# A change to a kernel

A Trainium2 kernel in raw Bass for eight cores. Each change is traced through the code before it is run; then its result is given, and at the end why.

## The inputs

From the reference program:

~~~python
kernel_name = 'mk_adaln_d1_jaxref_2048_075c8a'
~~~

The reference program's inputs, by name, type and shape, before any split over the cores:

~~~text
L0_attn_x: float32 [4, 2048, 2048]
L0_attn_wq: float32 [2048, 2048]
L0_attn_wk: float32 [2048, 2048]
L0_attn_wv: float32 [2048, 2048]
L0_attn_wo: float32 [2048, 2048]
L0_ffn_w1: float32 [8192, 2048]
L0_ffn_w2: float32 [8192, 2048]
L0_ffn_w3: float32 [2048, 8192]
L0_c: float32 [4, 2048]
L0_wmod: float32 [2048, 12288]
~~~

## The kernel

This version passes the check below. Parts that the changes do not touch are left out, as marked.

~~~python
import math
from contextlib import ExitStack
import numpy as np
import concourse.bass as bass
import concourse.mybir as mybir
from concourse.bass_utils import run_bass_kernel_spmd
F32 = mybir.dt.float32
BF16 = mybir.dt.bfloat16
AF = mybir.ActivationFunctionType
ALU = mybir.AluOpType
AX = mybir.AxisListType
B, T, D, NH, HD = 4, 2048, 2048, 16, 128
DFF = 8192
NKC = D // 128
NFC = DFF // 128
OWN = 1024
NTT = OWN // 128
SCALE_S = 1.0 / math.sqrt(HD)
MAGIC = 12582912.0
MODV = (2, 4, 3, 5)
TWO_PI = 2.0 * math.pi
CW1 = float(np.float32(TWO_PI))
# ... lines 23 to 25 left out
PI_HALF = float(np.float32(math.pi / 2))
PI_HALF_LO = float(np.float64(math.pi / 2) - np.float64(np.float32(math.pi / 2)))
PI_F = float(np.float32(math.pi))
NU = NH * NTT
# ... lines 30 to 56 left out
ITEMS = []
# ... lines 58 to 65 left out
INDEX = {it: n for n, it in enumerate(ITEMS)}
FREED = []
for n, it in enumerate(ITEMS):
    FREED.append(n // 2 + 1)
DONE = {it: n + 1 for it, n in INDEX.items()}
ROPE_ORDER = [n for n, it in enumerate(ITEMS) if it[0] in "KQ"]
ROPED = {ITEMS[n]: m for m, n in enumerate(ROPE_ORDER)}
PIECES = [("k", 0), ("q", 0)]
# ... lines 74 to 77 left out
PIECE = {pc: n for n, pc in enumerate(PIECES)}
def piece_item(n):
    kind, i = PIECES[n]
    return {"k": ("K", i, 3), "q": ("Q", i, 1), "m": ("M", i // 2, 0)}[kind]
def piece_done(n):
    return DONE[piece_item(n)]
UNIT_OF = {it: u for u in range(NU) for it in unit_items(u) if it}
PIECES_AT = {u: [n for n in range(5, len(PIECES))
                 if UNIT_OF.get(piece_item(n - 5), -1) + 1 == u] for u in range(NU)}
NABS = 128
def build(nc):
    x_d = nc.dram_tensor("x", [T, D], F32, kind="ExternalInput").ap()
    cvec_d = nc.dram_tensor("cvec", [128, NKC], F32, kind="ExternalInput").ap()
    pos_d = nc.dram_tensor("pos", [1, T], F32, kind="ExternalInput").ap()
    wmc_d = nc.dram_tensor("wmc", [8, 128, NKC, 512], F32, kind="ExternalInput").ap()
    wmr_d = nc.dram_tensor("wmr", [D, 4 * D], F32, kind="ExternalInput").ap()
    wq_d = nc.dram_tensor("wq", [NH, 128, NKC, 128], F32, kind="ExternalInput").ap()
    wk_d = nc.dram_tensor("wk", [NH, 128, NKC, 128], F32, kind="ExternalInput").ap()
    wv_d = nc.dram_tensor("wv", [4, 128, NKC, 512], F32, kind="ExternalInput").ap()
    wo_d = nc.dram_tensor("wo", [4, 128, NKC, 512], F32, kind="ExternalInput").ap()
    w1_d = nc.dram_tensor("w1", [NFC, 128, NKC * 128], F32, kind="ExternalInput").ap()
    w2_d = nc.dram_tensor("w2", [NFC, 128, NKC * 128], F32, kind="ExternalInput").ap()
    w3_d = nc.dram_tensor("w3", [4 * 16, 128, 4 * 512], F32, kind="ExternalInput").ap()
    out_d = nc.dram_tensor("out", [OWN, D], F32, kind="ExternalOutput").ap()
    y_d = nc.dram_tensor("yspill", [NH, 128, OWN], BF16, kind="Internal").ap()
    x2_d = nc.dram_tensor("x2spill", [OWN, D], F32, kind="Internal").ap()
    row_d = nc.dram_tensor("modrow", [4, D], F32, kind="Internal").ap()
# ... lines 105 to 109 left out
    def sb(name, shape, dtype, kb):
        return nc.alloc_sbuf_tensor_at(name, shape, dtype, offset=base + int(kb * 1024)).ap()
    idf = sb("idf", [128, 128], F32, 0)
    onf = sb("onf", [128, 128], F32, 0.5)
# ... lines 114 to 120 left out
    cst = sb("cst", [128, 4], F32, 4.09375)
    st = sb("st", [128, 24], F32, 4.125)
    mv = sb("mv", [128, 4], F32, 4.25)
# ... lines 124 to 128 left out
    tk = sb("tk", [128, 16], F32, 4.4375)
# ... lines 130 to 159 left out
    xres = sb("xres", [128, 2 * 2048], F32, 97)
    atmp = sb("atmp", [128, 1024], F32, 129)
    h2b = [sb("h2a", [128, 2048], F32, 181), sb("h2b", [128, 2048], F32, 69)]
    qtb = [sb("qta", [128, 2048], BF16, 77), sb("qtb", [128, 2048], BF16, 197)]
    gab = sb("gab", [128, 2048], F32, 189)
    cbb = sb("cbb", [128, 2048], F32, 165)
    sbb = sb("sbb", [128, 2048], F32, 173)
# ... lines 167 to 178 left out
    etmp = sb("etmp", [128, 2 * 512], F32, 153)
    xo = [sb("xoa%d" % i, [128, 512], F32, 157 + 2 * i) for i in range(4)]
    xo += [sb("xob%d" % i, [128, 512], F32, 197 + 2 * i) for i in range(4)]
    dg1 = sb("dg1", [128, 128], F32, 207)
    assert base + int(207.5 * 1024) <= nc.sbuf_top
    PA = nc.alloc_psum_tensor("PA", [128, 2048], F32).ap()
    PB = nc.alloc_psum_tensor("PB", [128, 1024], F32).ap()
    PC = nc.alloc_psum_tensor("PC", [128, 1024], F32).ap()
    stack = ExitStack()
    def sem(name):
        return stack.enter_context(nc.semaphore(name))
    def sems(name, n):
        return [sem("%s%d" % (name, i)) for i in range(n)]
# ... lines 192 to 194 left out
    ga_ld, cs_ld, gb_ld = sem("ga_ld"), sem("cs_ld"), sem("gb_ld")
    xr_ld, x2_st = sems("xr_ld", 2), sems("x2_st", 2)
# ... lines 197 to 201 left out
    v_max, v_bias, v_gate = sem("v_max"), sem("v_bias"), sem("v_gate")
    v_rec, v_norm, v_tc, v_row = sem("v_rec"), sem("v_norm"), sem("v_tc"), sem("v_row")
    v_ws, v_ev, v_x2, v_bn2, v_ag2 = sem("v_ws"), sem("v_ev"), sem("v_x2"), sem("v_bn2"), sem("v_ag2")
    v_rs2, v_cb, v_mx2, v_tk, v_q = sem("v_rs2"), sem("v_cb"), sem("v_mx2"), sem("v_tk"), sem("v_q")
    v_dg, v_du = sem("v_dg"), sem("v_du")
    v_t, v_tern, v_u1, v_h, v_mx = sem("v_t"), sem("v_tern"), sem("v_u1"), sem("v_h"), sem("v_mx")
    v_bd, v_qt, v_q3, v_acc, v_out = sem("v_bd"), sem("v_qt"), sem("v_q3"), sem("v_acc"), sem("v_out")
    a_rope, a_silu, a_std, a_ln, a_exp = (
        sem("a_rope"), sem("a_silu"), sem("a_std"), sem("a_ln"), sem("a_exp"))
    a_abs, a_std2, a_h2, a_sq2 = sem("a_abs"), sem("a_std2"), sem("a_h2"), sem("a_sq2")
    a_rt, a_qm, a_q12, a_mg, a_su, a_sqh, a_bd = (
        sem("a_rt"), sem("a_qm"), sem("a_q12"), sem("a_mg"), sem("a_su"), sem("a_sqh"), sem("a_bd"))
    p_sb, p_sq, p_init = sem("p_sb"), sem("p_sq"), sem("p_init")
    pe_mod, pe_ln, pe_g, pe_s, pe_t = (
        sem("pe_mod"), sem("pe_ln"), sem("pe_g"), sem("pe_s"), sem("pe_t"))
    pe_ws, pe_wo, pe_qt, pe_du, pe_f, pe_bd = (
        sem("pe_ws"), sem("pe_wo"), sem("pe_qt"), sem("pe_du"), sem("pe_f"), sem("pe_bd"))
    pe_f2, pe_acc = sem("pe_f2"), sem("pe_acc")
    def part(t, i, n):
        return t[:, i * n:(i + 1) * n]
    G = [part(PC, 0, 512), part(PC, 1, 512)]
    TB = [part(PB, 0, 512).bitcast(BF16), part(PB, 1, 512).bitcast(BF16)]
    LNB = [part(PA, i, 512).bitcast(BF16) for i in range(4)] + TB
# ... lines 225 to 229 left out
    ACC = [part(PA, i, 512) for i in range(4)] + [part(PB, i, 512) for i in range(2)] + G
# ... lines 231 to 234 left out
    LAST_PROJ = DONE[("Q", 15, 1)]
    mxt, amx, ainv, s3, dd, ms, rs3, m3 = [part(tok8, i, 8) for i in range(8)]
    def freed_for(items):
        need = [0, 0]
        for it in items:
            n = INDEX[it]
            need[n % 2] = max(need[n % 2], FREED[n])
        return need
    def chunk(n):
        return flat[n // 128][(n % 128) * 131072:(n % 128 + 1) * 131072].rearrange(
            "(p n) -> p n", p=128)
    def ring_of(tau, hf):
        return 3 * tau + hf if tau < 128 else 384 + 2 * (tau - 128) + hf
    def sync_program(e):
# ... lines 249 to 263 left out
        def load_abs(n):
            e.dma_start(out=part(absr, n % 4, 1024), in_=chunk(n)).then_inc(abs_ld[n % 4], 16)
# ... lines 266 to 296 left out
        e.wait_ge(pe_g, DONE[("AV", 63, 0)])
        e.dma_start(out=part(xres, 0, 2048), in_=x_d[0:128, :]).then_inc(xr_ld[0], 16)
        e.wait_ge(a_abs, NABS)
        e.wait_ge(v_abs, NABS)
        e.dma_start(out=cbb[:, :], in_=row_d[1:2, :].broadcast_to((128, D))).then_inc(cs_ld, 16)
        e.dma_start(out=sbb[:, :], in_=row_d[2:3, :].broadcast_to((128, D))).then_inc(cs_ld, 16)
        e.dma_start(out=part(xres, 1, 2048), in_=x_d[128:256, :]).then_inc(xr_ld[1], 16)
        for tt in range(NTT):
            e.wait_ge(v_x2, 2 * tt + 2)
            e.dma_start(out=x2_d[tt * 128:(tt + 1) * 128, :],
                        in_=part(xres, tt % 2, 2048)).then_inc(x2_st[tt % 2], 16)
            if tt + 2 < NTT:
                e.wait_ge(x2_st[tt % 2], 16 * (tt // 2 + 1))
                e.wait_ge(a_h2, tt + 1)
                e.dma_start(out=part(xres, tt % 2, 2048),
                            in_=x_d[(tt + 2) * 128:(tt + 3) * 128, :]).then_inc(xr_ld[tt % 2], 16)
        def slot_free(n):
            m = n - 4
            if m < 0:
                e.wait_ge(v_cb, 8)
                e.wait_ge(p_sb, 8)
            elif m < 384 and m % 3 == 2:
                e.wait_ge(a_abs, NABS + m // 3 + 1)
            elif m < 384:
                e.wait_ge(v_t, 2 * (m // 3) + m % 3 + 1)
            else:
                e.wait_ge(v_t, 256 + m - 384 + 1)
        def load_tile(tau):
            src = (w1_d, w2_d)[tau % 2][tau // 2] if tau < 128 else w3_d[tau - 128]
            for hf in range(2):
                n = ring_of(tau, hf)
                slot_free(n)
                e.dma_start(out=part(wld, n % 4, 1024),
                            in_=part(src, hf, 1024)).then_inc(w_ld[n % 4], 16)
            if tau < 128:
                n = 3 * tau + 2
                slot_free(n)
                e.dma_start(out=part(wld, n % 4, 1024),
                            in_=chunk(256 + tau)).then_inc(w_ld[n % 4], 16)
# ... lines 336 to 340 left out
        def load_x2(m):
            dgq, tt = m // 8, m % 8
            e.dma_start(out=xo[tt][:, :],
                        in_=x2_d[tt * 128:(tt + 1) * 128, dgq * 512:(dgq + 1) * 512]).then_inc(
                x2_ld[tt], 16)
        def store_out(m):
            dgq, tt = m // 8, m % 8
            e.wait_ge(v_out, m + 1)
            e.dma_start(out=out_d[tt * 128:(tt + 1) * 128, dgq * 512:(dgq + 1) * 512],
                        in_=xo[tt][:, :]).then_inc(out_st[tt], 16)
# ... lines 351 to 364 left out
        for tt in range(8):
            store_out(24 + tt)
        for tt in range(8):
            e.wait_ge(out_st[tt], 16 * 4)
    def gpsimd_program(e):
# ... lines 370 to 374 left out
        def load_piece(n):
            kind, i = PIECES[n]
            if n >= 5:
                e.wait_ge(pe_g, piece_done(n - 5))
            if kind == "m":
                v, kc = MODV[i // 16] - 2, i % 16
                src = wmr_d[kc * 128:(kc + 1) * 128, v * D:(v + 1) * D]
            else:
                src = (wk_d if kind == "k" else wq_d)[i].rearrange("p k n -> p (k n)")
            e.dma_start(out=part(wrg, n % 5, 2048), in_=src).then_inc(wr_ld[n % 5], 16)
        def load_wv(g):
            if g:
                e.wait_ge(pe_g, DONE[("V", g - 1, 15)])
            e.dma_start(out=wvb[:, :], in_=wv_d[g].rearrange("p k n -> p (k n)")).then_inc(wv_ld, 16)
        def load_wo(c):
            e.dma_start(out=wob[c][:, :],
                        in_=wo_d[c].rearrange("p k n -> p (k n)")).then_inc(wo_ld[c], 16)
        def rotate(kind, h, t):
# ... lines 393 to 409 left out
            e.tensor_tensor(out=dst[0:64, cs], in0=src[0:64, :], in1=rt2[:, :],
                            op=ALU.add).then_inc(p_kq)
        load_wv(0)
        for n in range(5):
# ... lines 414 to 431 left out
        e.wait_ge(pe_g, LAST_PROJ)
        load_wo(2)
        load_wo(3)
        e.wait_ge(cs_ld, 32)
        for tt in range(NTT):
            e.wait_ge(v_cb, tt + 1)
            e.tensor_tensor(out=h2b[tt % 2][:, :], in0=h2b[tt % 2][:, :], in1=sbb[:, :],
                            op=ALU.add).then_inc(p_sb)
        e.wait_ge(v_q, NTT)
        e.memset(sqacc[:, :], 0.0).then_inc(p_init)
        e.wait_ge(p_init, 1)
        for f in range(NFC):
            e.wait_ge(a_sqh, f + 1)
            if f:
                e.wait_ge(p_sq, f)
            e.tensor_tensor(out=sqacc[:, :], in0=sqacc[:, :], in1=ubuf[:, :],
                            op=ALU.add).then_inc(p_sq)
    def vector_program(e):
        e.memset(cst[:, 0:1], 1e-5)
        e.memset(cst[:, 1:2], 1e-6)
        e.memset(cst[:, 2:3], MAGIC)
        e.memset(tab[:, 3:4], 10000.0)
        e.memset(onf[:, :], 1.0).then_inc(v_const)
        hl2 = hl.rearrange("p (k t) -> p k t", t=2)
        e.wait_ge(a_silu, 1)
        e.tensor_copy(out=hl2[:, :, 0], in_=cvec[:, NKC:2 * NKC]).then_inc(v_hl)
        e.wait_ge(v_hl, 1)
        e.tensor_tensor(out=hl2[:, :, 1], in0=cvec[:, NKC:2 * NKC], in1=hl2[:, :, 0],
                        op=ALU.subtract).then_inc(v_hl)
        e.tensor_copy(out=smat.rearrange("p (k t) -> p k t", t=32),
                      in_=hl2[:, :, 0:1].broadcast_to((128, NKC, 32))).then_inc(v_hl)
        e.wait_ge(ld_small, 64)
        e.tensor_copy(out=idb[:, :], in_=idf[:, :]).then_inc(v_hl)
        e.wait_ge(a_rope, 6)
        for q in range(4):
# ... lines 467 to 474 left out
            e.tensor_scalar(out=rn[:, :], in0=ra[:, :], scalar1=R2PI, scalar2=MAGIC,
                            op0=ALU.mult, op1=ALU.add).then_inc(v_rope)
            e.wait_ge(v_rope, n + 2)
            e.tensor_scalar_add(out=rn[:, :], in0=rn[:, :], scalar1=-MAGIC).then_inc(v_rope)
            if q:
                e.wait_ge(a_rope, 6 + q)
            e.wait_ge(v_rope, n + 3)
            e.scalar_tensor_tensor(out=rr[:, :], in0=rn[:, :], scalar=-CW1, in1=ra[:, :],
                                   op0=ALU.mult, op1=ALU.add).then_inc(v_rope)
            for i, cw in enumerate((CW2, CW3)):
                e.wait_ge(v_rope, n + 4 + i)
                e.scalar_tensor_tensor(out=rr[:, :], in0=rn[:, :], scalar=-cw, in1=rr[:, :],
                                       op0=ALU.mult, op1=ALU.add).then_inc(v_rope)
            e.wait_ge(v_rope, n + 6)
            if tb == 0:
# ... lines 490 to 505 left out
        def ln_evict(m):
            tg, kp = m // 8, m % 8
            e.wait_ge(pe_ln, m + 1)
            for kc in (2 * kp, 2 * kp + 1):
                e.tensor_scalar(out=h_sb[:, kc * T + tg * 512:kc * T + (tg + 1) * 512],
                                in0=part(LNB[m % 6], kc % 2, 512), scalar1=modc[:, kc:kc + 1],
                                scalar2=modc[:, 16 + kc:17 + kc], op0=ALU.mult,
                                op1=ALU.add).then_inc(v_ln)
# ... lines 514 to 583 left out
        def unit_evict(it):
            if it and it[0] == "M":
                add_row(it[1])
        def copy_t(u):
            for hf in range(2):
                e.wait_ge(pe_t, 2 * u + hf + 1)
                e.tensor_copy(out=ptr4[:, 8 * hf:8 * hf + 8, u % 4 * 128:(u % 4 + 1) * 128],
                              in_=TB[hf].rearrange("p (k s) -> p k s", k=8)).then_inc(v_tc)
        def abs_sum(n):
            e.wait_ge(abs_ld[n % 4], 16 * (n // 4 + 1))
            e.tensor_reduce(out=accw[:, n:n + 1], in_=part(absr, n % 4, 1024), axis=AX.X,
                            op=ALU.add, apply_absolute_value=True).then_inc(v_abs)
        for u in range(NU):
            e.wait_ge(pe_s, u + 1)
            e.tensor_reduce(out=nm[:, u % 4:u % 4 + 1], in_=PA[:, :], axis=AX.X, op=ALU.max,
                            negate=True).then_inc(v_max)
            e.wait_ge(v_max, u + 1)
            e.tensor_scalar_mul(out=nm[:, 4 + u % 4:5 + u % 4], in0=nm[:, u % 4:u % 4 + 1],
# ... lines 602 to 614 left out
        copy_t(NU - 1)
        e.wait_ge(a_abs, NABS)
        e.wait_ge(v_abs, NABS)
        e.tensor_reduce(out=wss[:, 0:2], in_=accw[:, 0:256].rearrange("p (w n) -> p w n", w=2),
                        axis=AX.X, op=ALU.add).then_inc(v_ws)
        def residual(tt):
            xt = part(xres, tt % 2, 2048)
            e.wait_ge(xr_ld[tt % 2], 16 * (tt // 2 + 1))
            for c in range(2):
                e.wait_ge(pe_wo, 4 * tt + 2 * c + 2)
                if tt or c:
                    e.wait_ge(v_x2, 2 * tt + c)
                e.tensor_tensor(out=atmp[:, :], in0=part(PA, c, 1024), in1=part(gab, c, 1024),
                                op=ALU.mult).then_inc(v_ev)
                e.wait_ge(v_ev, 2 * tt + c + 1)
                e.tensor_tensor(out=part(xt, c, 1024), in0=part(xt, c, 1024), in1=atmp[:, :],
                                op=ALU.add).then_inc(v_x2)
            e.wait_ge(v_x2, 2 * tt + 2)
            if tt:
                e.wait_ge(v_ag2, tt)
            for c in range(4):
                i = e.bn_stats(out=st[:, c * 6:(c + 1) * 6], in_=part(xt, c, 512))
            i.then_inc(v_bn2)
            e.wait_ge(v_bn2, tt + 1)
            e.bn_aggr(out=mv[:, 0:2], in_=st[:, :]).then_inc(v_ag2)
        def token_scale(tt):
            n = 6 * tt
            e.wait_ge(p_sb, tt + 1)
            e.tensor_reduce(out=tk[:, 1:2], in_=h2b[tt % 2][:, :], axis=AX.X, op=ALU.max,
                            apply_absolute_value=True).then_inc(v_mx2)
            if tt == 0:
                e.wait_ge(pe_ws, 1)
                e.tensor_scalar(out=wsm[:, 0:2], in0=G[0][:, 0:2], scalar1=1.0 / (DFF * D),
                                scalar2=1e-5, op0=ALU.mult, op1=ALU.max).then_inc(v_ws)
                e.wait_ge(v_ws, 2)
                e.reciprocal(out=rws[:, 0:2], in_=wsm[:, 0:2]).then_inc(v_ws)
            e.wait_ge(a_rt, tt + 1)
            e.reciprocal(out=tk[:, 3:4], in_=tk[:, 2:3]).then_inc(v_tk)
            e.wait_ge(v_mx2, tt + 1)
            e.wait_ge(v_tk, n + 1)
            e.tensor_scalar(out=tk[:, 4:5], in0=tk[:, 1:2], scalar1=tk[:, 3:4], scalar2=1e-5,
                            op0=ALU.mult, op1=ALU.max).then_inc(v_tk)
            e.wait_ge(v_tk, n + 2)
            e.reciprocal(out=tk[:, 5:6], in_=tk[:, 4:5]).then_inc(v_tk)
            e.tensor_scalar(out=d1c[:, tt:tt + 1], in0=tk[:, 4:5], scalar1=wsm[:, 0:1],
                            scalar2=1.0 / 127.0, op0=ALU.mult, op1=ALU.mult).then_inc(v_tk)
            e.tensor_scalar(out=d2c[:, tt:tt + 1], in0=tk[:, 4:5], scalar1=wsm[:, 1:2],
                            scalar2=1.0 / 127.0, op0=ALU.mult, op1=ALU.mult).then_inc(v_tk)
            e.wait_ge(v_tk, n + 3)
            e.tensor_scalar(out=tk[:, 6:7], in0=tk[:, 5:6], scalar1=tk[:, 3:4], scalar2=127.0,
                            op0=ALU.mult, op1=ALU.mult).then_inc(v_tk)
        def quantise(tt):
            e.wait_ge(a_qm, tt + 1)
            e.tensor_scalar_add(out=qtb[tt % 2][:, :], in0=h2b[tt % 2][:, :],
                                scalar1=-MAGIC).then_inc(v_q)
            e.wait_ge(v_tk, 6 * tt + 4)
            if tt:
                e.wait_ge(pe_du, tt)
            e.tensor_scalar_mul(out=dg1[:, :], in0=idf[:, :],
                                scalar1=d1c[:, tt:tt + 1]).then_inc(v_dg)
        def put_du(tt):
            e.wait_ge(pe_du, tt + 1)
            e.tensor_copy(out=part(du1, tt, 128), in_=G[1][:, 0:128]).then_inc(v_du)
        e.wait_ge(ga_ld, 16)
        for tt in range(NTT + 1):
            if tt < NTT:
                residual(tt)
            if tt:
                token_scale(tt - 1)
            if tt < NTT:
                e.wait_ge(a_std2, tt + 1)
                if tt:
                    e.wait_ge(a_h2, tt)
                e.reciprocal(out=mv[:, 3:4], in_=mv[:, 2:3]).then_inc(v_rs2)
                e.wait_ge(v_rs2, 2 * tt + 1)
                e.tensor_scalar(out=tk[:, 0:1], in0=mv[:, 0:1], scalar1=mv[:, 3:4], scalar2=-1.0,
                                op0=ALU.mult, op1=ALU.mult).then_inc(v_rs2)
            if tt:
                quantise(tt - 1)
            if tt < NTT:
                if tt == 0:
                    e.wait_ge(cs_ld, 32)
                e.wait_ge(a_h2, tt + 1)
                e.tensor_tensor(out=h2b[tt % 2][:, :], in0=h2b[tt % 2][:, :], in1=cbb[:, :],
                                op=ALU.mult).then_inc(v_cb)
            if tt >= 2:
                put_du(tt - 2)
        put_du(NTT - 1)
        def make_tern(tau):
            if 3 <= tau < 131:
                e.wait_ge(pe_f, 2 * (tau - 3) + 2)
            elif tau >= 131 and tau % 16 == 2:
                e.wait_ge(pe_acc, 8 * ((tau - 131) // 16 + 1))
            elif tau >= 131:
                e.wait_ge(pe_f2, 15 * ((tau - 131) // 16) + (tau - 131) % 16 + 1)
            tn = part(tern, tau % 3, 2048)
            for hf in range(2):
                e.wait_ge(a_mg, 2 * tau + hf + 1)
                e.tensor_scalar(out=part(tn, hf, 1024), in0=part(wld, ring_of(tau, hf) % 4, 1024),
                                scalar1=MAGIC, scalar2=-1.0, op0=ALU.subtract,
                                op1=ALU.max).then_inc(v_t)
            e.wait_ge(v_t, 2 * tau + 2)
            e.tensor_scalar_min(out=tn, in0=tn, scalar1=1.0).then_inc(v_tern)
        def gate_mult(f):
# ... lines 719 to 723 left out
            if f:
                e.wait_ge(v_mx, 2 * f)
                e.tensor_tensor(out=mxb[:, :], in0=mxb[:, :], in1=part(hff, f, OWN),
                                op=ALU.max).then_inc(v_mx)
            else:
                e.tensor_copy(out=mxb[:, :], in_=part(hff, 0, OWN)).then_inc(v_mx)
            e.wait_ge(v_mx, 2 * f + 1)
            e.scalar_tensor_tensor(out=mxb[:, :], in0=part(hff, f, OWN), scalar=-1.0,
                                   in1=mxb[:, :], op0=ALU.mult, op1=ALU.max).then_inc(v_mx)
        make_tern(0)
        make_tern(1)
        e.wait_ge(v_du, NTT)
        for f in range(NFC):
            if f:
                gate_mult(f - 1)
            if f == NFC - 1:
                e.wait_ge(a_abs, NABS + 128)
                e.tensor_reduce(out=wss[:, 2:3], in_=accw[:, 256:384], axis=AX.X,
                                op=ALU.add).then_inc(v_ws)
                e.wait_ge(pe_ws, 2)
                e.tensor_scalar(out=wsm[:, 2:3], in0=PA[:, 0:1], scalar1=1.0 / (DFF * D),
                                scalar2=1e-5, op0=ALU.mult, op1=ALU.max).then_inc(v_ws)
                e.wait_ge(v_ws, 5)
                e.reciprocal(out=rws[:, 2:3], in_=wsm[:, 2:3]).then_inc(v_ws)
            make_tern(2 * f + 2)
            e.wait_ge(pe_f, 4 * f + 2)
            if f:
                e.wait_ge(p_sq, f)
            e.tensor_tensor(out=ubuf[:, :], in0=U1[f % 2], in1=du1[:, :],
                            op=ALU.mult).then_inc(v_u1)
# ... lines 754 to 756 left out
        e.tensor_reduce(out=mxt, in_=PA[:, 0:512].bitcast(BF16).rearrange("p (t n) -> p t n", t=8),
                        axis=AX.X, op=ALU.max, apply_absolute_value=True).then_inc(v_bd)
        e.wait_ge(v_bd, 1)
        e.tensor_tensor(out=mxt, in0=mxt, in1=d2c[:, :], op=ALU.mult).then_inc(v_bd)
        e.wait_ge(v_bd, 2)
        e.tensor_scalar_max(out=amx, in0=mxt, scalar1=1e-8).then_inc(v_bd)
        e.wait_ge(v_bd, 3)
        e.reciprocal(out=ainv, in_=amx).then_inc(v_bd)
        e.wait_ge(v_bd, 4)
        e.scalar_tensor_tensor(out=s3, in0=ainv, scalar=127.0, in1=d2c[:, :], op0=ALU.mult,
# ... lines 767 to 774 left out
        def quant3(k3):
            e.tensor_tensor(out=part(qt3, k3 % 2, 1024), in0=part(hff, k3, OWN), in1=sbc[:, :],
                            op=ALU.mult).then_inc(v_qt)
            e.wait_ge(v_qt, k3 + 1)
            e.tensor_scalar(out=part(hff, k3, OWN), in0=part(qt3, k3 % 2, 1024), scalar1=MAGIC,
                            scalar2=MAGIC, op0=ALU.add, op1=ALU.subtract).then_inc(v_q3)
        def out_scale():
            e.tensor_tensor(out=dd, in0=d2c[:, :], in1=d2c[:, :], op=ALU.mult).then_inc(v_bd)
            e.wait_ge(pe_bd, 3)
            e.wait_ge(v_bd, 8)
            e.scalar_tensor_tensor(out=ms, in0=PB[:, 0:8], scalar=1.0 / DFF, in1=dd, op0=ALU.mult,
                                   op1=ALU.mult).then_inc(v_bd)
        def out_scale2():
            e.wait_ge(a_bd, 1)
            e.reciprocal(out=rs3, in_=ms).then_inc(v_bd)
            e.wait_ge(v_bd, 10)
            e.tensor_tensor(out=m3, in0=mxt, in1=rs3, op=ALU.mult).then_inc(v_bd)
            e.wait_ge(v_bd, 11)
            e.tensor_scalar(out=m3, in0=m3, scalar1=1e-5, scalar2=1.0 / 127.0, op0=ALU.max,
                            op1=ALU.mult).then_inc(v_bd)
            e.wait_ge(v_bd, 12)
            e.tensor_scalar_mul(out=m3, in0=m3, scalar1=wsm[:, 2:3]).then_inc(v_bd)
            e.wait_ge(v_bd, 13)
            e.wait_ge(gb_ld, 16)
        def finish(m):
            dgq, tt = m // 8, m % 8
            e.wait_ge(pe_acc, m + 1)
            e.scalar_tensor_tensor(out=part(etmp, m % 2, 512), in0=ACC[tt], scalar=m3[:, tt:tt + 1],
                                   in1=part(gbb, dgq, 512), op0=ALU.mult,
                                   op1=ALU.mult).then_inc(v_acc)
            e.wait_ge(x2_ld[tt], 16 * (dgq + 1))
            e.wait_ge(v_acc, m + 1)
            e.tensor_tensor(out=xo[tt][:, :], in0=xo[tt][:, :], in1=part(etmp, m % 2, 512),
                            op=ALU.add).then_inc(v_out)
# ... lines 809 to 821 left out
    def scalar_program(e):
# ... lines 823 to 840 left out
        def ln_std(t):
            e.wait_ge(v_ag, t + 1)
            e.activation(out=mv[:, 2:3], in_=mv[:, 1:2], func=AF.Sqrt,
                         bias=cst[:, 0:1]).then_inc(a_std)
        def ln_evict(m):
            tg, kp = m // 8, m % 8
            e.wait_ge(pe_ln, m + 1)
            for kc in (2 * kp, 2 * kp + 1):
                e.activation(out=h_sb[:, kc * T + tg * 512:kc * T + (tg + 1) * 512],
                             in_=part(LNB[m % 6], kc % 2, 512), func=AF.Identity,
                             scale=modc[:, kc:kc + 1], bias=modc[:, 16 + kc:17 + kc]).then_inc(a_ln)
        def evict(it):
            if it is None or it[0] == "M":
                return
            n = INDEX[it]
            ps = G[n % 2]
            e.wait_ge(pe_g, n + 1)
            if it[0] in "KQ":
                m = ROPED[it]
                if m >= 2:
                    e.wait_ge(p_kq, m - 1)
                e.activation(out=raw[m % 2][:, :], in_=ps[:, :],
                             func=AF.Identity).then_inc(g_free[n % 2])
            elif it[0] == "V":
                _, g, t = it
                e.activation(out=part(part(vsb, g % 2, NKC * 512), t, 512), in_=ps[:, :],
                             func=AF.Identity).then_inc(g_free[n % 2])
            else:
                p = it[1]
                if p < 60:
                    if p >= 2:
                        e.wait_ge(y_st[p % 2], 16 * (p // 2))
                    dst = part(yst, p % 2, 256)
                else:
                    dst = part(part(ysb, 15, OWN), p - 60, 256)
                e.activation(out=dst, in_=ps[:, 0:256], func=AF.Identity).then_inc(g_free[n % 2])
        for t in range(4):
            ln_std(t)
# ... lines 879 to 892 left out
        def abs_sum(n, buf, ld, cnt):
            e.wait_ge(ld, cnt)
            e.activation(out=buf, in_=buf, func=AF.Abs, accum_out=accw[:, n:n + 1]).then_inc(a_abs)
        for u in range(NU):
            if u:
# ... lines 898 to 905 left out
            n = 2 * u
            abs_sum(n, part(absr, n % 4, 1024), abs_ld[n % 4], 16 * (n // 4 + 1))
        evict(("AV", 63, 0))
        def norm2(tt):
            e.wait_ge(v_rs2, 2 * tt + 2)
            if tt >= 2:
                e.wait_ge(v_q, tt - 1)
            e.activation(out=h2b[tt % 2][:, :], in_=part(xres, tt % 2, 2048), func=AF.Identity,
                         scale=mv[:, 3:4], bias=tk[:, 0:1]).then_inc(a_h2)
        def square2(tt):
            e.wait_ge(p_sb, tt + 1)
            if tt >= 2:
                e.wait_ge(pe_qt, 2 * tt - 2)
            e.activation(out=qtb[tt % 2][:, :], in_=h2b[tt % 2][:, :], func=AF.Square,
                         accum_out=tk[:, 7:8]).then_inc(a_sq2)
            e.wait_ge(a_sq2, tt + 1)
            e.activation(out=tk[:, 2:3], in_=tk[:, 7:8], func=AF.Sqrt, scale=1.0 / D,
                         bias=cst[:, 1:2]).then_inc(a_rt)
        def scale2(tt):
            e.wait_ge(v_tk, 6 * tt + 6)
            e.activation(out=h2b[tt % 2][:, :], in_=h2b[tt % 2][:, :], func=AF.Identity,
                         scale=tk[:, 6:7], bias=cst[:, 2:3]).then_inc(a_qm)
        def copy_q(tt):
            for hf in range(2):
                e.wait_ge(pe_qt, 2 * tt + hf + 1)
                e.activation(out=q123[:, 8 * hf:8 * hf + 8, tt * 128:(tt + 1) * 128],
                             in_=TB[hf].rearrange("p (k s) -> p k s", k=8),
                             func=AF.Identity).then_inc(a_q12)
        for tt in range(NTT + 1):
            if tt:
                square2(tt - 1)
            if tt < NTT:
                e.wait_ge(v_ag2, tt + 1)
                e.activation(out=mv[:, 2:3], in_=mv[:, 1:2], func=AF.Sqrt,
                             bias=cst[:, 0:1]).then_inc(a_std2)
            if tt:
                scale2(tt - 1)
            if tt < NTT:
                norm2(tt)
            if tt >= 2:
                copy_q(tt - 2)
        copy_q(NTT - 1)
        def round_w(tau):
            col = tau % 2 if tau < 128 else 2
            if tau == 0:
                e.wait_ge(v_ws, 3)
            elif tau == 128:
                e.wait_ge(v_ws, 6)
            for hf in range(2):
                n = ring_of(tau, hf)
                e.wait_ge(w_ld[n % 4], 16 * (n // 4 + 1))
                e.activation(out=part(wld, n % 4, 1024), in_=part(wld, n % 4, 1024),
                             func=AF.Identity, scale=rws[:, col:col + 1],
                             bias=cst[:, 2:3]).then_inc(a_mg)
            if tau < 128:
                n = 3 * tau + 2
                abs_sum(256 + tau, part(wld, n % 4, 1024), w_ld[n % 4], 16 * (n // 4 + 1))
        def square_h(f):
            e.wait_ge(v_h, f + 1)
            e.activation(out=ubuf[:, :], in_=part(hff, f, OWN), func=AF.Square).then_inc(a_sqh)
        round_w(0)
        round_w(1)
        for f in range(NFC):
# ... lines 969 to 971 left out
            e.wait_ge(v_u1, f + 1)
            e.activation(out=ubuf[:, :], in_=ubuf[:, :], func=AF.Silu).then_inc(a_su)
            round_w(2 * f + 3)
        square_h(NFC - 1)
        round_w(130)
        round_w(131)
        e.wait_ge(v_bd, 9)
        e.activation(out=ms, in_=ms, func=AF.Sqrt, bias=cst[:, 1:2]).then_inc(a_bd)
        for tau in range(132, 192):
            round_w(tau)
    def tensor_program(e):
# ... lines 983 to 1007 left out
        def bank_wait(n):
            if n >= 2:
                e.wait_ge(g_free[n % 2], FREED[n - 2])
# ... lines 1011 to 1028 left out
        def weigh_values(p):
            n, h = INDEX[("AV", p, 0)], p // 4
            vs = part(vsb, (h // 4) % 2, NKC * 512)
            bank_wait(n)
            if p % 16 == 0:
                for b, cnt in enumerate(freed_for([("V", h // 4, t) for t in range(16)])):
                    e.wait_ge(g_free[b], cnt)
            e.wait_ge(v_tc, 4 * p + 4)
            for kk in range(NKC):
                i = e.matmul(G[n % 2][:, 0:256],
                             vs[:, kk * 512 + (h % 4) * 128:kk * 512 + (h % 4 + 1) * 128],
                             ptr[:, kk * 512 + (p % 2) * 256:kk * 512 + (p % 2 + 1) * 256],
                             start=(kk == 0), stop=(kk == NKC - 1))
            i.then_inc(pe_g)
        def mod_rows(i):
            n = INDEX[("M", i, 0)]
            bank_wait(n)
            for r in range(2):
                pc = PIECE[("m", 2 * i + r)]
                kc = (2 * i + r) % 16
                e.wait_ge(wr_ld[pc % 5], 16 * (pc // 5 + 1))
                for j in range(4):
                    ins = e.matmul(G[n % 2][32 * j:32 * j + 32, :], part(smat, kc, 32),
                                   part(part(wrg, pc % 5, 2048), j, 512),
                                   start=(r == 0), stop=(r == 1))
            ins.then_inc(pe_g)
        def item(it):
            if it is None:
                return
            if it[0] == "AV":
                weigh_values(it[1])
            elif it[0] == "M":
                mod_rows(it[1])
            else:
                project(*it)
        def scores(u):
            h, i = u // 8, u % 8
            if i == 0:
                e.wait_ge(p_kq, 6 * (h + 1))
            if u:
                e.wait_ge(a_exp, u)
            for kb in range(4):
                ins = e.matmul(part(PA, kb, 512), part(part(qsb, h % 2, OWN), i, 128),
                               part(part(ksb, h % 2, T), kb, 512), start=True, stop=True)
            ins.then_inc(pe_s)
        def transpose_p(u):
            e.wait_ge(v_norm, u + 1)
            for hf in range(2):
                if u:
                    e.wait_ge(v_tc, 2 * u - 1 + hf)
                for j in range(8):
                    i = e.matmul(part(TB[hf], j, 128), part(part(pex, u % 2, 2048), 8 * hf + j, 128),
                                 idb[:, :], is_transpose=True)
                i.then_inc(pe_t)
# ... lines 1083 to 1099 left out
        transpose_p(NU - 1)
        weigh_values(63)
        def transpose_q(tt):
            e.wait_ge(v_q, tt + 1)
            for hf in range(2):
                if tt:
                    e.wait_ge(a_q12, 2 * tt - 1 + hf)
                for j in range(8):
                    i = e.matmul(part(TB[hf], j, 128), part(qtb[tt % 2], 8 * hf + j, 128),
                                 idb[:, :], is_transpose=True)
                i.then_inc(pe_qt)
            e.wait_ge(v_dg, tt + 1)
            if tt:
                e.wait_ge(v_du, tt)
            e.matmul(G[1][:, 0:128], onf[:, :], dg1[:, :], start=True, stop=True).then_inc(pe_du)
        e.wait_ge(y_ld, 16)
        for b, cnt in enumerate(freed_for([("AV", p, 0) for p in range(60, 64)])):
            e.wait_ge(g_free[b], cnt)
        e.wait_ge(a_exp, NU)
        for tt in range(NTT):
            for c in range(4):
                if tt == 0:
                    e.wait_ge(wo_ld[c], 16)
                else:
                    e.wait_ge(v_ev, 2 * tt - 1 + c // 2)
                for kc in range(NKC):
                    i = e.matmul(part(PA, c, 512),
                                 ysb[:, kc * OWN + tt * 128:kc * OWN + (tt + 1) * 128],
                                 part(wob[c], kc, 512), start=(kc == 0), stop=(kc == NKC - 1))
                i.then_inc(pe_wo)
                if tt == 0 and c == 1:
                    e.wait_ge(v_ws, 1)
                    e.matmul(G[0][:, 0:2], onf[:, :], wss[:, 0:2], start=True,
                             stop=True).then_inc(pe_ws)
                if tt >= 2 and c == 1:
                    transpose_q(tt - 2)
        transpose_q(NTT - 2)
        transpose_q(NTT - 1)
        e.wait_ge(a_q12, 16)
        e.wait_ge(v_ev, 16)
        e.wait_ge(v_du, NTT)
        for f in range(NFC):
            for w, us in enumerate((U1, U2)):
# ... lines 1143 to 1152 left out
                if f == NFC - 1 and w == 0:
                    e.wait_ge(v_h, NFC - 1)
                    e.wait_ge(v_ws, 4)
                    e.matmul(PA[:, 0:1], onf[:, :], wss[:, 2:3], start=True,
                             stop=True).then_inc(pe_ws)
        e.wait_ge(v_mx, 2 * NFC)
        e.wait_ge(v_ws, 5)
        for tt in range(8):
# ... lines 1161 to 1168 left out
        for tt in range(8):
# ... lines 1170 to 1196 left out
def _host_prep(inputs, b, half):
    x = np.asarray(inputs["L0_attn_x"][b])
    own = half * OWN
    pos = (np.arange(T) + own) % T
    c = np.asarray(inputs["L0_c"][b])
    return {"x": np.ascontiguousarray(x[pos]).astype(np.float32),
            "cvec": np.ascontiguousarray(c.reshape(NKC, 128).T).astype(np.float32),
            "pos": pos.astype(np.float32).reshape(1, T)}
def _til(w, no, ni):
    return np.ascontiguousarray(
        np.asarray(w).reshape(no // 128, 128, ni // 128, 128).transpose(0, 3, 2, 1)
    ).astype(np.float32)
def _wide(w):
    return np.ascontiguousarray(
        np.asarray(w).T.reshape(NKC, 128, 4, 512).transpose(2, 1, 0, 3)).astype(np.float32)
# ... lines 1212 to 1247 left out
~~~

## The check

Each version is built for the chip and then run in the instruction-level simulator with its race detector on. The run must end, and the outputs must be finite and agree with the reference within bounds. A version can fail by a data race, a semaphore race, a deadlock, NaN or inf, wrong values, a read of memory that it has not written, or a refusal by the build. The simulator fills memory that was never written with NaN and refuses most reads of bytes that still belong to an earlier tile.

## Change 1, to the kernel above

~~~diff
--- before.py
+++ after.py
@@ -179,7 +179,7 @@
     etmp = sb("etmp", [128, 2 * 512], F32, 153)
     xo = [sb("xoa%d" % i, [128, 512], F32, 157 + 2 * i) for i in range(4)]
     xo += [sb("xob%d" % i, [128, 512], F32, 197 + 2 * i) for i in range(4)]
-    dg1 = sb("dg1", [128, 128], F32, 207)
+    dg1 = [sb("dg1a", [128, 128], F32, 207), sb("dg1b", [128, 128], F32, 205)]
     assert base + int(207.5 * 1024) <= nc.sbuf_top
     PA = nc.alloc_psum_tensor("PA", [128, 2048], F32).ap()
     PB = nc.alloc_psum_tensor("PB", [128, 1024], F32).ap()
@@ -202,16 +202,16 @@
     v_max, v_bias, v_gate = sem("v_max"), sem("v_bias"), sem("v_gate")
     v_rec, v_norm, v_tc, v_row = sem("v_rec"), sem("v_norm"), sem("v_tc"), sem("v_row")
     v_ws, v_ev, v_x2, v_bn2, v_ag2 = sem("v_ws"), sem("v_ev"), sem("v_x2"), sem("v_bn2"), sem("v_ag2")
-    v_rs2, v_cb, v_mx2, v_tk, v_q = sem("v_rs2"), sem("v_cb"), sem("v_mx2"), sem("v_tk"), sem("v_q")
+    v_rs2, v_h2, v_mx2, v_tk = sem("v_rs2"), sem("v_h2"), sem("v_mx2"), sem("v_tk")
     v_dg, v_du = sem("v_dg"), sem("v_du")
     v_t, v_tern, v_u1, v_h, v_mx = sem("v_t"), sem("v_tern"), sem("v_u1"), sem("v_h"), sem("v_mx")
     v_bd, v_qt, v_q3, v_acc, v_out = sem("v_bd"), sem("v_qt"), sem("v_q3"), sem("v_acc"), sem("v_out")
     a_rope, a_silu, a_std, a_ln, a_exp = (
         sem("a_rope"), sem("a_silu"), sem("a_std"), sem("a_ln"), sem("a_exp"))
-    a_abs, a_std2, a_h2, a_sq2 = sem("a_abs"), sem("a_std2"), sem("a_h2"), sem("a_sq2")
+    a_abs, a_std2, a_qs, a_sq2 = sem("a_abs"), sem("a_std2"), sem("a_qs"), sem("a_sq2")
     a_rt, a_qm, a_q12, a_mg, a_su, a_sqh, a_bd = (
         sem("a_rt"), sem("a_qm"), sem("a_q12"), sem("a_mg"), sem("a_su"), sem("a_sqh"), sem("a_bd"))
-    p_sb, p_sq, p_init = sem("p_sb"), sem("p_sq"), sem("p_init")
+    p_sq, p_init = sem("p_sq"), sem("p_init")
     pe_mod, pe_ln, pe_g, pe_s, pe_t = (
         sem("pe_mod"), sem("pe_ln"), sem("pe_g"), sem("pe_s"), sem("pe_t"))
     pe_ws, pe_wo, pe_qt, pe_du, pe_f, pe_bd = (
@@ -307,14 +307,13 @@
                         in_=part(xres, tt % 2, 2048)).then_inc(x2_st[tt % 2], 16)
             if tt + 2 < NTT:
                 e.wait_ge(x2_st[tt % 2], 16 * (tt // 2 + 1))
-                e.wait_ge(a_h2, tt + 1)
+                e.wait_ge(v_h2, 2 * tt + 1)
                 e.dma_start(out=part(xres, tt % 2, 2048),
                             in_=x_d[(tt + 2) * 128:(tt + 3) * 128, :]).then_inc(xr_ld[tt % 2], 16)
         def slot_free(n):
             m = n - 4
             if m < 0:
-                e.wait_ge(v_cb, 8)
-                e.wait_ge(p_sb, 8)
+                e.wait_ge(v_h2, 2 * NTT)
             elif m < 384 and m % 3 == 2:
                 e.wait_ge(a_abs, NABS + m // 3 + 1)
             elif m < 384:
@@ -432,12 +431,7 @@
         e.wait_ge(pe_g, LAST_PROJ)
         load_wo(2)
         load_wo(3)
-        e.wait_ge(cs_ld, 32)
-        for tt in range(NTT):
-            e.wait_ge(v_cb, tt + 1)
-            e.tensor_tensor(out=h2b[tt % 2][:, :], in0=h2b[tt % 2][:, :], in1=sbb[:, :],
-                            op=ALU.add).then_inc(p_sb)
-        e.wait_ge(v_q, NTT)
+        e.wait_ge(a_qs, NTT)
         e.memset(sqacc[:, :], 0.0).then_inc(p_init)
         e.wait_ge(p_init, 1)
         for f in range(NFC):
@@ -450,6 +444,7 @@
         e.memset(cst[:, 0:1], 1e-5)
         e.memset(cst[:, 1:2], 1e-6)
         e.memset(cst[:, 2:3], MAGIC)
+        e.memset(cst[:, 3:4], -MAGIC)
         e.memset(tab[:, 3:4], 10000.0)
         e.memset(onf[:, :], 1.0).then_inc(v_const)
         hl2 = hl.rearrange("p (k t) -> p k t", t=2)
@@ -617,31 +612,50 @@
         e.wait_ge(v_abs, NABS)
         e.tensor_reduce(out=wss[:, 0:2], in_=accw[:, 0:256].rearrange("p (w n) -> p w n", w=2),
                         axis=AX.X, op=ALU.add).then_inc(v_ws)
-        def residual(tt):
+        def residual(tt, c):
             xt = part(xres, tt % 2, 2048)
-            e.wait_ge(xr_ld[tt % 2], 16 * (tt // 2 + 1))
-            for c in range(2):
-                e.wait_ge(pe_wo, 4 * tt + 2 * c + 2)
-                if tt or c:
-                    e.wait_ge(v_x2, 2 * tt + c)
-                e.tensor_tensor(out=atmp[:, :], in0=part(PA, c, 1024), in1=part(gab, c, 1024),
-                                op=ALU.mult).then_inc(v_ev)
-                e.wait_ge(v_ev, 2 * tt + c + 1)
-                e.tensor_tensor(out=part(xt, c, 1024), in0=part(xt, c, 1024), in1=atmp[:, :],
-                                op=ALU.add).then_inc(v_x2)
+            if c == 0:
+                e.wait_ge(xr_ld[tt % 2], 16 * (tt // 2 + 1))
+            e.wait_ge(pe_wo, 4 * tt + 2 * c + 2)
+            if tt or c:
+                e.wait_ge(v_x2, 2 * tt + c)
+            e.tensor_tensor(out=atmp[:, :], in0=part(PA, c, 1024), in1=part(gab, c, 1024),
+                            op=ALU.mult).then_inc(v_ev)
+            e.wait_ge(v_ev, 2 * tt + c + 1)
+            e.tensor_tensor(out=part(xt, c, 1024), in0=part(xt, c, 1024), in1=atmp[:, :],
+                            op=ALU.add).then_inc(v_x2)
+        def stats2(tt):
+            xt = part(xres, tt % 2, 2048)
             e.wait_ge(v_x2, 2 * tt + 2)
             if tt:
-                e.wait_ge(v_ag2, tt)
+                e.wait_ge(v_h2, 2 * tt)
             for c in range(4):
                 i = e.bn_stats(out=st[:, c * 6:(c + 1) * 6], in_=part(xt, c, 512))
             i.then_inc(v_bn2)
             e.wait_ge(v_bn2, tt + 1)
             e.bn_aggr(out=mv[:, 0:2], in_=st[:, :]).then_inc(v_ag2)
+        def modulate(tt):
+            h2 = h2b[tt % 2][:, :]
+            if tt == 0:
+                e.wait_ge(cs_ld, 32)
+            if tt >= 2:
+                e.wait_ge(a_qs, tt - 1)
+            e.wait_ge(v_ag2, tt + 1)
+            e.scalar_tensor_tensor(out=h2, in0=part(xres, tt % 2, 2048), scalar=mv[:, 0:1],
+                                   in1=cbb[:, :], op0=ALU.subtract, op1=ALU.mult).then_inc(v_h2)
+            e.wait_ge(a_std2, tt + 1)
+            e.reciprocal(out=mv[:, 3:4], in_=mv[:, 2:3]).then_inc(v_rs2)
+            e.wait_ge(v_rs2, tt + 1)
+            e.wait_ge(v_h2, 2 * tt + 1)
+            e.scalar_tensor_tensor(out=h2, in0=h2, scalar=mv[:, 3:4], in1=sbb[:, :],
+                                   op0=ALU.mult, op1=ALU.add).then_inc(v_h2)
+            e.wait_ge(v_h2, 2 * tt + 2)
+            if tt:
+                e.wait_ge(v_tk, 6 * tt)
+            e.tensor_reduce(out=tk[:, 1:2], in_=h2, axis=AX.X, op=ALU.max,
+                            apply_absolute_value=True).then_inc(v_mx2)
         def token_scale(tt):
             n = 6 * tt
-            e.wait_ge(p_sb, tt + 1)
-            e.tensor_reduce(out=tk[:, 1:2], in_=h2b[tt % 2][:, :], axis=AX.X, op=ALU.max,
-                            apply_absolute_value=True).then_inc(v_mx2)
             if tt == 0:
                 e.wait_ge(pe_ws, 1)
                 e.tensor_scalar(out=wsm[:, 0:2], in0=G[0][:, 0:2], scalar1=1.0 / (DFF * D),
@@ -656,21 +670,19 @@
                             op0=ALU.mult, op1=ALU.max).then_inc(v_tk)
             e.wait_ge(v_tk, n + 2)
             e.reciprocal(out=tk[:, 5:6], in_=tk[:, 4:5]).then_inc(v_tk)
+            if tt:
+                e.wait_ge(a_qm, tt)
+            e.wait_ge(v_tk, n + 3)
+            e.tensor_scalar(out=tk[:, 6:7], in0=tk[:, 5:6], scalar1=tk[:, 3:4], scalar2=127.0,
+                            op0=ALU.mult, op1=ALU.mult).then_inc(v_tk)
             e.tensor_scalar(out=d1c[:, tt:tt + 1], in0=tk[:, 4:5], scalar1=wsm[:, 0:1],
                             scalar2=1.0 / 127.0, op0=ALU.mult, op1=ALU.mult).then_inc(v_tk)
             e.tensor_scalar(out=d2c[:, tt:tt + 1], in0=tk[:, 4:5], scalar1=wsm[:, 1:2],
                             scalar2=1.0 / 127.0, op0=ALU.mult, op1=ALU.mult).then_inc(v_tk)
-            e.wait_ge(v_tk, n + 3)
-            e.tensor_scalar(out=tk[:, 6:7], in0=tk[:, 5:6], scalar1=tk[:, 3:4], scalar2=127.0,
-                            op0=ALU.mult, op1=ALU.mult).then_inc(v_tk)
-        def quantise(tt):
-            e.wait_ge(a_qm, tt + 1)
-            e.tensor_scalar_add(out=qtb[tt % 2][:, :], in0=h2b[tt % 2][:, :],
-                                scalar1=-MAGIC).then_inc(v_q)
-            e.wait_ge(v_tk, 6 * tt + 4)
-            if tt:
-                e.wait_ge(pe_du, tt)
-            e.tensor_scalar_mul(out=dg1[:, :], in0=idf[:, :],
+            if tt >= 2:
+                e.wait_ge(pe_du, tt - 1)
+            e.wait_ge(v_tk, n + 5)
+            e.tensor_scalar_mul(out=dg1[tt % 2][:, :], in0=idf[:, :],
                                 scalar1=d1c[:, tt:tt + 1]).then_inc(v_dg)
         def put_du(tt):
             e.wait_ge(pe_du, tt + 1)
@@ -678,28 +690,16 @@
         e.wait_ge(ga_ld, 16)
         for tt in range(NTT + 1):
             if tt < NTT:
-                residual(tt)
+                residual(tt, 0)
             if tt:
                 token_scale(tt - 1)
             if tt < NTT:
-                e.wait_ge(a_std2, tt + 1)
-                if tt:
-                    e.wait_ge(a_h2, tt)
-                e.reciprocal(out=mv[:, 3:4], in_=mv[:, 2:3]).then_inc(v_rs2)
-                e.wait_ge(v_rs2, 2 * tt + 1)
-                e.tensor_scalar(out=tk[:, 0:1], in0=mv[:, 0:1], scalar1=mv[:, 3:4], scalar2=-1.0,
-                                op0=ALU.mult, op1=ALU.mult).then_inc(v_rs2)
-            if tt:
-                quantise(tt - 1)
-            if tt < NTT:
-                if tt == 0:
-                    e.wait_ge(cs_ld, 32)
-                e.wait_ge(a_h2, tt + 1)
-                e.tensor_tensor(out=h2b[tt % 2][:, :], in0=h2b[tt % 2][:, :], in1=cbb[:, :],
-                                op=ALU.mult).then_inc(v_cb)
-            if tt >= 2:
-                put_du(tt - 2)
-        put_du(NTT - 1)
+                residual(tt, 1)
+                stats2(tt)
+                modulate(tt)
+            if tt >= 3:
+                put_du(tt - 3)
+        put_du(NTT - 2)
         def make_tern(tau):
             if 3 <= tau < 131:
                 e.wait_ge(pe_f, 2 * (tau - 3) + 2)
@@ -730,7 +730,9 @@
             e.wait_ge(v_mx, 2 * f + 1)
             e.scalar_tensor_tensor(out=mxb[:, :], in0=part(hff, f, OWN), scalar=-1.0,
                                    in1=mxb[:, :], op0=ALU.mult, op1=ALU.max).then_inc(v_mx)
+        e.wait_ge(a_qs, NTT)
         make_tern(0)
+        put_du(NTT - 1)
         make_tern(1)
         e.wait_ge(v_du, NTT)
         for f in range(NFC):
@@ -906,14 +908,8 @@
             n = 2 * u
             abs_sum(n, part(absr, n % 4, 1024), abs_ld[n % 4], 16 * (n // 4 + 1))
         evict(("AV", 63, 0))
-        def norm2(tt):
-            e.wait_ge(v_rs2, 2 * tt + 2)
-            if tt >= 2:
-                e.wait_ge(v_q, tt - 1)
-            e.activation(out=h2b[tt % 2][:, :], in_=part(xres, tt % 2, 2048), func=AF.Identity,
-                         scale=mv[:, 3:4], bias=tk[:, 0:1]).then_inc(a_h2)
         def square2(tt):
-            e.wait_ge(p_sb, tt + 1)
+            e.wait_ge(v_h2, 2 * tt + 2)
             if tt >= 2:
                 e.wait_ge(pe_qt, 2 * tt - 2)
             e.activation(out=qtb[tt % 2][:, :], in_=h2b[tt % 2][:, :], func=AF.Square,
@@ -921,10 +917,13 @@
             e.wait_ge(a_sq2, tt + 1)
             e.activation(out=tk[:, 2:3], in_=tk[:, 7:8], func=AF.Sqrt, scale=1.0 / D,
                          bias=cst[:, 1:2]).then_inc(a_rt)
-        def scale2(tt):
-            e.wait_ge(v_tk, 6 * tt + 6)
+        def quantise(tt):
+            e.wait_ge(v_tk, 6 * tt + 4)
             e.activation(out=h2b[tt % 2][:, :], in_=h2b[tt % 2][:, :], func=AF.Identity,
                          scale=tk[:, 6:7], bias=cst[:, 2:3]).then_inc(a_qm)
+            e.wait_ge(a_qm, tt + 1)
+            e.activation(out=qtb[tt % 2][:, :], in_=h2b[tt % 2][:, :], func=AF.Identity,
+                         bias=cst[:, 3:4]).then_inc(a_qs)
         def copy_q(tt):
             for hf in range(2):
                 e.wait_ge(pe_qt, 2 * tt + hf + 1)
@@ -933,17 +932,15 @@
                              func=AF.Identity).then_inc(a_q12)
         for tt in range(NTT + 1):
             if tt:
-                square2(tt - 1)
+                quantise(tt - 1)
             if tt < NTT:
                 e.wait_ge(v_ag2, tt + 1)
                 e.activation(out=mv[:, 2:3], in_=mv[:, 1:2], func=AF.Sqrt,
                              bias=cst[:, 0:1]).then_inc(a_std2)
-            if tt:
-                scale2(tt - 1)
-            if tt < NTT:
-                norm2(tt)
-            if tt >= 2:
-                copy_q(tt - 2)
+                square2(tt)
+            if tt >= 3:
+                copy_q(tt - 3)
+        copy_q(NTT - 2)
         copy_q(NTT - 1)
         def round_w(tau):
             col = tau % 2 if tau < 128 else 2
@@ -1100,7 +1097,7 @@
         transpose_p(NU - 1)
         weigh_values(63)
         def transpose_q(tt):
-            e.wait_ge(v_q, tt + 1)
+            e.wait_ge(a_qs, tt + 1)
             for hf in range(2):
                 if tt:
                     e.wait_ge(a_q12, 2 * tt - 1 + hf)
@@ -1111,7 +1108,7 @@
             e.wait_ge(v_dg, tt + 1)
             if tt:
                 e.wait_ge(v_du, tt)
-            e.matmul(G[1][:, 0:128], onf[:, :], dg1[:, :], start=True, stop=True).then_inc(pe_du)
+            e.matmul(G[1][:, 0:128], onf[:, :], dg1[tt % 2][:, :], start=True, stop=True).then_inc(pe_du)
         e.wait_ge(y_ld, 16)
         for b, cnt in enumerate(freed_for([("AV", p, 0) for p in range(60, 64)])):
             e.wait_ge(g_free[b], cnt)
@@ -1131,7 +1128,7 @@
                     e.wait_ge(v_ws, 1)
                     e.matmul(G[0][:, 0:2], onf[:, :], wss[:, 0:2], start=True,
                              stop=True).then_inc(pe_ws)
-                if tt >= 2 and c == 1:
+                if tt >= 2 and c == 3:
                     transpose_q(tt - 2)
         transpose_q(NTT - 2)
         transpose_q(NTT - 1)
~~~

### Trace

1. The diff, in order.
- `dg1` becomes two SBUF tiles at 207 and 205 KiB.
- `v_cb`, `v_q`, `a_h2` and `p_sb` go; `v_h2` and `a_qs` come.
- Sync: the `xres` reload waits on `v_h2 >= 2*tt+1`; `slot_free` waits on `v_h2 >= 16`.
- GpSimd: the shift add is removed; the `sqacc` memset waits on `a_qs >= 8`.
- Vector: `cst[:, 3:4] = -MAGIC`; `residual(tt, c)` is split; `stats2` and `modulate` are new. `token_scale` is reordered and writes `dg1[tt % 2]`. `put_du` moves to lag 3, with the last one after `make_tern(0)`.
- Scalar: `norm2` goes; `quantise` does both passes. `square2(tt)` now runs in trip `tt`, and `copy_q` lags by 3.
- Tensor: `transpose_q` waits on `a_qs`, reads `dg1[tt % 2]`, and moves from `c == 1` to `c == 3`.

2. Space for `dg1b`. It covers 205 to 205.5 KiB. The printed neighbours are `xob3` at 203 to 205 and `dg1a` at 207 to 207.5, so neither overlaps. The assert still covers 207.5. Buffers on left-out lines 167 to 178 cannot be judged.

3. Constant column. `cst` is `[128, 4]`, so column 3 is in bounds. It is written on Vector before the `onf` memset that signals `v_const`. Its first reader is Scalar's `quantise(0)`, which waits on `v_tk >= 4`, far down the Vector stream after many semaphore waits. No unwritten read follows.

4. `modulate`. Its operands are SBUF fp32, with a `[128, 1]` scalar and one further tensor, which is legal for `scalar_tensor_tensor`. Is `mv` safe?
- `mv[:, 0:1]` is read after `v_ag2 >= tt+1`. It is next overwritten by `stats2(tt+1)`, which waits on `v_h2 >= 2*tt+2`, both reads being done.
- `mv[:, 3:4]` is written after that same wait of its own trip, so its old reader has finished.
- Scalar rewrites `mv[:, 2:3]` only after the next `v_ag2`, which follows that `v_h2`, which follows the reciprocal.

Arithmetic: (x - mean)·c, then ·rstd + s, equals the old (x·rstd - mean·rstd)·c + s. The values agree up to rounding.

5. `h2b` reuse. `modulate(2)` writes `h2b[0]` after `a_qs >= 1`, so `quantise(0)` has finished both passes, and the maximum read preceded `quantise(0)` through `v_mx2 >= 1`. `square2(0)` ran before it as well, through `a_rt`. This closes. `xres[0]` is reloaded after `v_h2 >= 1` and the `x2_st` wait; `bn_stats` precedes that `v_h2` through `v_ag2`.

6. `tk` and `v_tk`. In `token_scale(0)` the increments are: column 3 gives 1, column 4 gives 2, column 5 gives 3, column 6 gives 4, `d1c` gives 5, `d2c` gives 6. `quantise` waits on `6*tt+4`, which covers column 6; the `dg1` write waits on `n+5`, which covers `d1c`. Rewriting column 6 waits on `a_qm >= tt`. Column 1 is rewritten after `v_tk >= 6*tt`. The counts match.

7. `dg1` and `G[1]`. `token_scale(2)` writes `dg1[0]` after `pe_du >= 1`, so `transpose_q(0)` has read it. The matmul of `transpose_q(k)` waits on `v_du >= k`. `put_du(k-1)` runs at the end of Vector trip `k+2`, whose last `pe_wo` need is `4*(k+2)+4`. Tensor signals that before `transpose_q(k)`, because the call now sits after group `c == 3`. No cycle arises here.

8. Scalar against Tensor around `qtb` and `TB`. The new Scalar trip is `quantise(tt-1)`, the std Sqrt, `square2(tt)`, then `copy_q(tt-3)` when `tt >= 3`. The waits involved are:
- `square2`: `if tt >= 2: e.wait_ge(pe_qt, 2 * tt - 2)`
- `transpose_q`: `if tt: e.wait_ge(a_q12, 2 * tt - 1 + hf)`
- `copy_q`: `e.wait_ge(pe_qt, 2 * tt + hf + 1)`, the printed incrementer of `a_q12`.

Could `square2` need a transpose that itself needs a later `copy_q`? By hand:
- Trips 0 and 1: `square2(0)` and `square2(1)` have no `pe_qt` wait. `quantise(0)` brings `a_qs` to 1.
- Trip 2: `quantise(1)` brings `a_qs` to 2. `square2(2)` needs `pe_qt >= 2`. Tensor at `tt = 2`, after `c == 3`, runs `transpose_q(0)`, which needs `a_qs >= 1` and has no `a_q12` wait. `pe_qt` becomes 2, and `square2(2)` proceeds. No `copy_q` runs in this trip, so `a_q12` stays 0.
- Trip 3: `quantise(2)` and the Sqrt run, then `square2(3)` needs `pe_qt >= 4`. That takes both halves of `transpose_q(1)`. Its first half needs `a_q12 >= 1`, which comes from `copy_q(0)`. `copy_q(0)` stands after `square2(3)` in Scalar's own stream.

9. Does anything break this cycle? Scalar is held at `pe_qt >= 4` with `pe_qt = 2`. Tensor is held at `a_q12 >= 1` with `a_q12 = 0`. The Trainium skill says ScalarE's queue is strict FIFO, and TensorE only pulls weight loads ahead while matmuls stay in order, so neither engine can skip its wait. No other printed line increments `pe_qt` or `a_q12`. Before the change, `square2(3)` ran in trip 4 and `copy_q(0)` in trip 2, so the needed count was already there.

10. Is the cycle reached? Vector trip 3 needs `pe_wo` 14 and 16, which Tensor signals before calling `transpose_q(1)`. `token_scale(2)` needs `a_rt >= 3`, from `square2(2)`, and `pe_du >= 1`, both available. `modulate(3)` needs `a_qs >= 2` and `a_std2 >= 4`, both available. So `v_h2` reaches 8 and `square2(3)` arrives at its `pe_qt` wait. Vector then passes `put_du(0)` and stops in `residual(4, 0)` on `pe_wo >= 18`. Sync and GpSimd stop behind `v_h2 >= 16` and `a_qs >= 8`.

11. Remaining places. `slot_free` at `v_h2 >= 16` alone would not cover `quantise(7)` reading `h2b[1]`, but whether `wld` lies there is on left-out lines; the run stops before this point. The moved `put_du(7)` is never reached. Left-out code in `gpsimd_program` and `sync_program` does not bear on the two waits.

12. Weighing. The cycle between `square2(3)` and `transpose_q(1)` holds on every schedule. No earlier race was found in trips 0 to 3 on the printed lines. The forecast is a deadlock in the fourth trip of the token loop.

Verdict before the run: it deadlocks (chance of passing: 2 in 100).

### Result

The version deadlocked.

~~~text
DeadlockException: Deadlock detected!
simulate(): machine quiescent with 5 timeline(s) still parked — deadlock:
  Core 0: PE waits for ACT, ACT waits for PE.
  Core 0: PE is stuck at I-19628 (EventSemaphore, just before kernel.py:1105): a_q12 (Sem207) is 0 and must be >= 1. ACT I-9798 (Activation, kernel.py:930) would add 1, but comes 5 instructions after I-9793, where ACT is stuck; 15 more instructions would add to it.
  Core 0: ACT is stuck at I-9793 (EventSemaphore, just before kernel.py:915): pe_qt (Sem221) is 2 and must be >= 4. PE I-19636 (Matmult, kernel.py:1105) would add 1, but comes 8 instructions after I-19628, where PE is stuck; 13 more instructions would add to it.
  Core 0: DVE is stuck at I-5778 (EventSemaphore, just before kernel.py:622): pe_wo (Sem220) is 16 and must be >= 18. PE I-19665 (Matmult, kernel.py:1123) would add 1, but comes 37 instructions after I-19628, where PE is stuck; 15 more instructions would add to it.
  Core 0: PL is stuck at I-3096 (EventSemaphore, just before kernel.py:435): a_qs (Sem203) is 3 and must be >= 8. ACT I-9804 (Activation, kernel.py:925) would add 1, but comes 11 instructions after I-9793, where ACT is stuck; 4 more instructions would add to it.
  Core 0: SP is stuck at I-847 (EventSemaphore, just before kernel.py:306): v_x2 (Sem177) is 8 and must be >= 10. DVE I-5782 (TensorTensor, kernel.py:625) would add 1, but comes 4 instructions after I-5778, where DVE is stuck; 7 more instructions would add to it.
~~~

## Trying a fix

Step 8 found it: ACT, before kernel.py:915, is `square2(3)` with `pe_qt` 2 of 4; PE, before kernel.py:1105, is `transpose_q(1)` with `a_q12` 0 of 1. The repair must issue `copy_q(tt - 3)` before `square2(tt)`; its own count, `pe_qt >= 2*tt-4`, comes from the previous Tensor trip.

~~~diff
--- before.py
+++ after.py
@@ -938,7 +938,8 @@
                 e.activation(out=mv[:, 2:3], in_=mv[:, 1:2], func=AF.Sqrt,
                              bias=cst[:, 0:1]).then_inc(a_std2)
-                square2(tt)
             if tt >= 3:
                 copy_q(tt - 3)
+            if tt < NTT:
+                square2(tt)
         copy_q(NTT - 2)
         copy_q(NTT - 1)
~~~

In trip 3 `copy_q(0)` needs only `pe_qt >= 2`, raises `a_q12` to 2, and `transpose_q(1)` then gives `square2(3)` its 4. The same holds to trip 7, and trip 8 still copies 5, then 6 and 7. No count changes. The risk is a fault the deadlock hid: `dg1b` at 205 KiB, or `make_tern(0)` before `put_du(7)`, against left-out buffers. Printed waits show none, so passing is likely. Chance of passing: 85 in 100.

The patched version passed the check.

The run confirms the forecast: all trips end and the check raises nothing about `dg1b` or `make_tern(0)` before `put_du(7)`; the patched version was not run on a chip. The patch cures the fault and keeps every part of the change. It gives up only `square2(tt)` being issued ahead of the copies. By the printed waits, `copy_q(tt - 3)` could also stand before `quantise(tt - 1)`; that was not run.

## Why change 1 failed

The deciding rule comes from the code: an engine's wait can be met only if the increments it needs do not stand, directly or through a partner's wait, behind that same wait in its own stream. Before the change, `copy_q(tt - 2)` closed each trip, ahead of the next trip's `square2`, and that order protected these lines. The skill pages give ScalarE a strict FIFO and list unsatisfiable semaphore waits as a hang cause, so a chip would hang too.

The trace in hindsight. The forecast was right. Step 8 decided it, and step 9 holds on why nothing breaks the cycle. Step 10's DVE stop at `pe_wo >= 18` is confirmed as well.

Step 10 is false where it says "Sync and GpSimd stop behind `v_h2 >= 16` and `a_qs >= 8`". GpSimd does, but Sync stops earlier, in its own token loop at `e.wait_ge(v_x2, 2 * tt + 2)` with `tt = 4`: `v_x2` is 8 and must reach 10.

Step 2 and step 11 leave `dg1b` against hidden buffers, and `wld` against `h2b[1]`, to left-out lines. The deadlock does not settle them; both pieces of code remain in the patched version, where the check raised nothing.

To carry over. When a change moves a producer's step earlier in an engine's loop and its matching copy-out later, list for one steady trip each engine's waits in stream order, and check that the count each wait needs is raised before the partner engine blocks on something later in the first engine's stream.
